# A change to a kernel

A Trainium2 kernel in Tile. Each change is traced through the code before it is run; then its result is given, and at the end why.

## The inputs

From the reference program:

~~~python
kernel_name = 'mk_macaron_d2_jaxref_r8_055f7f'
~~~

The reference program's inputs, by name, type and shape:

~~~text
L0_attn_x: float32 [4, 512, 128]
L0_attn_w_qkv: float32 [128, 384]
L0_attn_w_proj: float32 [128, 128]
L0_attn_b_proj: float32 [128]
L0_ffn_g1: float32 [128]
L0_ffn_Wq: float32 [128, 128]
L0_ffn_Wdkv: float32 [128, 64]
L0_ffn_Wuk: float32 [64, 128]
L0_ffn_Wuv: float32 [64, 128]
L0_ffn_Wo: float32 [128, 128]
L0_ffn_g2: float32 [128]
L0_ffn_gate_w: float32 [128, 8]
L0_ffn_w1: float32 [8, 128, 256]
L0_ffn_w2: float32 [8, 256, 128]
L1_attn_ln1_g: float32 [4, 128]
L1_attn_ln1_b: float32 [4, 128]
L1_attn_Wq: float32 [4, 128, 256]
L1_attn_bq: float32 [4, 256]
L1_attn_Wk: float32 [4, 128, 256]
L1_attn_bk: float32 [4, 256]
L1_attn_w_g: float32 [4, 256, 1]
L1_attn_Wp: float32 [4, 256, 256]
L1_attn_bp: float32 [4, 256]
L1_attn_Wf: float32 [4, 256, 128]
L1_attn_bf: float32 [4, 128]
L1_attn_ln2_g: float32 [4, 128]
L1_attn_ln2_b: float32 [4, 128]
L1_attn_W1: float32 [4, 128, 512]
L1_attn_b1: float32 [4, 512]
L1_attn_W2: float32 [4, 512, 128]
L1_attn_b2: float32 [4, 128]
L1_ffn_Wr: float32 [8, 128]
L1_ffn_Wqkv: float32 [8, 128, 384]
L1_ffn_Wo: float32 [8, 128, 128]
~~~

## The kernel

This version passes the check below. Parts that the changes do not touch are left out, as marked.

~~~python
from contextlib import ExitStack
import concourse.bass as bass
import concourse.tile as tile
from concourse import mybir
from concourse._compat import with_exitstack
from concourse.masks import make_causal_mask, make_identity
F32 = mybir.dt.float32
BF16 = mybir.dt.bfloat16
AF = mybir.ActivationFunctionType
ALU = mybir.AluOpType
AX = mybir.AxisListType
P = 128
B = 4
NC = 4
T = NC * P
NG = 4
NH = 16
HD = P // NH
GAP, LAG = 6, 2
NE = 8
FH = 2
KSEL = T // 8
NPAIR = NE // 2
DEPTH = 4
NROT = 64
HROT = NROT // 2
AT_T, AT_G, YG = P + NROT, P + NROT + 1, P + NROT + 1 + NE
NEG = -1.0e30
# ... lines 29 to 31 left out
def tile_macaron(ctx: ExitStack, tc: tile.TileContext, a: dict, out: bass.AP):
    nc = tc.nc
    const = ctx.enter_context(tc.tile_pool(name="const", bufs=1))
    small = ctx.enter_context(tc.tile_pool(name="small", bufs=4))
    psum = [
        ctx.enter_context(tc.tile_pool(name=f"ps{i}", bufs=1, space=bass.MemoryType.PSUM)) for i in range(8)
    ]
    free, clock = [0.0] * 8, [0.0]
    def bank(hold=1.6):
        i = min(range(8), key=lambda i: free[i])
        free[i] = max(free[i], clock[0]) + hold
        return psum[i].tile([P, T], F32, tag="bank", name="bank")
    def bank_kept():
        i = min(range(8), key=lambda i: free[i])
        free[i] = float("inf")
        def give():
            free[i] = clock[0] + 1.0
        return psum[i].tile([P, T], F32, tag="bank", name="sum"), give
    X = const.tile([P, B, NC, P], F32, name="X")
    Y = const.tile([P, B, NC, P], F32, name="Y")
    for b in range(B):
        nc.sync.dma_start(X[:, b], a["x"][b].rearrange("(c p) d -> p c d", p=P))
    def load(name, shape, src, eng=nc.scalar):
        t = const.tile(shape, F32, name=f"sb_{name}")
        eng.dma_start(t, src)
        return t
# ... lines 58 to 66 left out
    ident = const.tile([P, P], F32, name="ident")
    make_identity(nc, ident)
    ident_h = const.tile([P, P], BF16, name="ident_h")
    nc.vector.tensor_copy(ident_h, ident)
    causal = const.tile([P, T], F32, name="causal")
    nc.gpsimd.memset(causal, 0.0)
    make_causal_mask(nc, causal[:, T - P : T], mask_val=NEG)
    paired = const.tile([P, P], BF16, name="paired")
    make_causal_mask(nc, paired, mask_val=NEG)
    nc.gpsimd.memset(paired[KSEL:P, 0:KSEL], NEG)
    mhalf = const.tile([P, 8], F32, name="mhalf")
    nc.gpsimd.memset(mhalf, -0.5)
    ones = const.tile([P, T], F32, name="ones")
    nc.gpsimd.memset(ones, 1.0)
    zeros = const.tile([4, T], F32, name="zeros")
    nc.gpsimd.memset(zeros, 0.0)
    before = const.tile([P, NE, NE], F32, name="before")
# ... lines 84 to 92 left out
    slots = const.tile([P, KSEL], F32, name="slots")
    nc.gpsimd.iota(
        slots, pattern=[[1, KSEL]], base=1, channel_multiplier=0, allow_small_or_imprecise_dtypes=True
    )
    places = const.tile([P, T], F32, name="places")
# ... lines 98 to 100 left out
    mine = const.tile([P, NPAIR, NE], F32, name="mine")
    nc.gpsimd.memset(mine, 0.0)
    for r in range(NPAIR):
        for i in range(2):
            nc.gpsimd.memset(mine[i * KSEL : (i + 1) * KSEL, r, 2 * r + i : 2 * r + i + 1], 1.0)
    def in_turn(runs):
        t = 0
        while runs:
            for start, run in list(runs):
                if start <= t and next(run, 0) == 0:
                    runs.remove((start, run))
            t += 1
    def rsqrt(src, n):
        r = small.tile([P, 8], F32, name="r")
        nc.gpsimd.tensor_tensor(r[:, 0:n], src, mhalf[:, 0:n], op=ALU.pow)
        return r
    def moments(src, mv=None):
        mv = small.tile([P, NC, 2], F32, name="mv")
        for _ in moments_steps(src, mv):
            pass
        return mv
    def moments_steps(src, mv):
        st = small.tile([P, NC, 6], F32, name="st")
        for c in range(NC):
            nc.vector.bn_stats(st[:, c, :], src[:, c, :])
            if c == 1:
                yield
        for c in range(NC):
            nc.vector.bn_aggr(mv[:, c, :], st[:, c, :])
    def ln_stats(src, eps):
        mv = moments(src)
        v = small.tile([P, NC], F32, name="v")
        nc.gpsimd.tensor_scalar(v, mv[:, :, 1], eps, None, ALU.add)
        return mv, rsqrt(v, NC)
    def ln_apply(dst, src, stats):
        mv, r = stats
        for c in range(NC):
            nc.vector.tensor_scalar(
                dst[:, c, :], src[:, c, :], mv[:, c, 0:1], r[:, c : c + 1], ALU.subtract, ALU.mult
            )
    def layernorm(dst, src, eps):
        ln_apply(dst, src, ln_stats(src, eps))
    def transposed(src):
        ps = bank()
        for c in range(NC):
            nc.tensor.transpose(ps[:, c * P : (c + 1) * P], src[:, c, :], ident)
        return ps
    def by_chunk(ps):
        return ps.rearrange("p (c d) -> p c d", d=P)
    a_wq = a_wk = a_wv = a_wo = a_bo = m_wr = m_wqkv = m_wo = l_cols = l_rows = None
    def load_attention():
        nonlocal a_wq, a_wk, a_wv, a_wo, a_bo
        a_wq = load("a_wq", [P, P], a["a_wq"], nc.sync)
        a_wk = load("a_wk", [P, P], a["a_wk"], nc.sync)
        a_wv = load("a_wv", [P, P], a["a_wv"], nc.sync)
        a_wo = load("a_wo", [P, P], a["a_wo"], nc.sync)
        a_bo = load("a_bo", [P, P], a["a_bo"].partition_broadcast(P), nc.sync)
    def load_later():
        nonlocal m_wr, m_wqkv, m_wo, l_cols, l_rows
        m_wr = load("m_wr", [P, NE], a["m_wr"], nc.scalar)
        m_wqkv = load("m_wqkv", [P, NE, 3 * P], a["m_wqkv"].rearrange("e i j -> i e j"), nc.scalar)
        m_wo = load("m_wo", [P, NE, P], a["m_wo"].rearrange("e j i -> j e i"), nc.scalar)
        l_cols = load("l_cols", [P, DEPTH, COL_N], a["l_cols"], nc.scalar)
        l_rows = load("l_rows", [P, DEPTH, ROW_N], a["l_rows"].partition_broadcast(P), nc.scalar)
    def first_layer():
        with (
            tc.tile_pool(name="wp", bufs=2) as wp,
            tc.tile_pool(name="heads", bufs=1) as hp,
            tc.tile_pool(name="scratch", bufs=2, space=bass.MemoryType.DRAM) as dp,
        ):
            qAs = [hp.tile([P, NG, T], F32, name=f"qA{i}") for i in range(2)]
            kAs = [hp.tile([P, NG, T], F32, name=f"kA{i}") for i in range(2)]
            vAs = [hp.tile([P, NC, NH, 32], F32, name=f"vA{i}") for i in range(2)]
            for i in range(2):
                nc.vector.memset(qAs[i], 0.0)
                nc.gpsimd.memset(kAs[i][P - 32 : P], 0.0)
            for vA in vAs:
                nc.gpsimd.memset(vA, 0.0)
                split = vA.rearrange("p c (u s) k -> p (c u) s k", s=2)
                for i in range(2):
                    nc.gpsimd.memset(split[:, :, i, 16 * i + HD : 16 * i + 2 * HD], 1.0)
            mixed = set()
            def by_columns(ps, w, rhs, start=True, stop=True):
                for j in range(w.shape[-1] // 32):
                    nc.tensor.matmul(
                        ps[32 * j : 32 * j + 32, :],
                        lhsT=w[:, 32 * j : 32 * j + 32],
                        rhs=rhs,
                        start=start,
                        stop=stop,
                        skip_group_check=True,
                    )
            class Task:
                def __init__(self, part, b, k):
                    self.part, self.b, self.k = part, b, k
                    self.causal = part != "full"
                    if self.causal:
                        self.units = []
                        for g in range(0, NG, 2):
                            for pieces in ([(g, 3)], [(g, 2), (g, 0)], [(g, 1), (g + 1, 1)], [(g + 1, 2), (g + 1, 0)], [(g + 1, 3)]):
                                at, unit = 0, []
                                for h, c in pieces:
                                    unit.append((h, c, at, (c + 1) * P))
                                    at += (c + 1) * P
                                self.units.append(unit)
                    else:
                        self.units = [[(g, c, 0, T)] for g in range(NG) for c in range(NC)]
                    self.last = {g: n for n, unit in enumerate(self.units) for g, _, _, _ in unit}
                    i = k % 2
                    self.qA, self.kA, self.vA = qAs[i], kAs[i], vAs[i]
                    self.ready = False
                def prepare(self):
                    b = self.b
                    while self.part == "full" and (0, b) not in mixed:
                        yield
                    h = wp.tile([P, NC, P], F32, name="h")
                    hT = wp.tile([P, T], F32, name="hT", bufs=1)
                    mv = small.tile([P, NC, 2], F32, name="mv")
                    yield from moments_steps(X[:, b], mv)
                    var = mv[:, :, 1]
                    v = small.tile([P, 2 * NC], F32, name="v2")
                    nc.gpsimd.tensor_scalar(v[:, 0:NC], var, 1e-5, None, ALU.add)
                    if self.causal:
                        nc.gpsimd.tensor_scalar(v[:, NC : 2 * NC], var, 1.0 + 1e-6, 1e-11, ALU.mult, ALU.add)
                    n = 2 * NC if self.causal else NC
                    r = rsqrt(v[:, 0:n], n)
                    yield
                    eng = nc.gpsimd if self.k else nc.vector
                    for c in range(NC):
                        at = n - NC + c
                        eng.tensor_scalar(
                            h[:, c, :], X[:, b, c, :], mv[:, c, 0:1], r[:, at : at + 1], ALU.subtract, ALU.mult
                        )
                    yield
                    if self.part == "full":
                        nc.gpsimd.tensor_tensor(
                            X[:, b], X[:, b], a_bo.unsqueeze(1).to_broadcast([P, NC, P]), op=ALU.add
                        )
                        nc.scalar.copy(hT, transposed(h))
                        yield
                        wq, wk, self.wv, src = a_wq, a_wk, a_wv, hT
                    else:
# ... lines 243 to 250 left out
                        src = wp.tile([64, T], F32, name="cT", bufs=1)
# ... lines 252 to 257 left out
                    self.qC = wp.tile([P, T], F32, name="qC", bufs=1)
# ... lines 259 to 262 left out
                    self.kC = wp.tile([P, T], F32, name="kC", bufs=1)
                    nc.scalar.copy(self.kC, ps)
                    self.ready = True
                def spread(self, g, second=None):
                    q, k = nc.sync, second or nc.sync
                    wide = [4, NG, T]
                    if self.k > 1:
                        q.dma_start(self.qA[HD : P : 32, g, :], zeros[0:4, :])
                    for j in range(4):
                        r0 = 32 * j
                        q.dma_start(self.qA[r0 : r0 + HD, g, :], self.qC[r0 + HD * g : r0 + HD * g + HD, :])
                    k.dma_start(self.kA[0 : P - HD * g, g, :], self.kC[HD * g : P, :])
                    if g == NG - 1:
                        k.dma_start(self.kA[HD : P : 32, :, :], ones[0:4, :].unsqueeze(1).to_broadcast(wide))
                def values(self):
                    pv = bank()
                    for c in range(NC):
                        nc.tensor.matmul(
                            pv[:, c * P : (c + 1) * P],
                            lhsT=self.src[:, c * P : (c + 1) * P],
                            rhs=self.wv,
                            start=True,
                            stop=True,
                        )
                    dst = self.vA.rearrange("p c (u s) k -> p (c u) s k", s=2)
                    heads = pv.rearrange("p (u s d) -> p u s d", s=2, d=HD)
                    for i in range(2):
                        nc.scalar.copy(dst[:, :, i, 16 * i : 16 * i + HD], heads[:, :, i, :])
# ... lines 291 to 303 left out
                def divided(self, half, oU):
                    if half == 0:
                        self.o = wp.tile([P, NC, P], F32, name="o")
                    ps = transposed(oU.rearrange("p (c q) -> p c q", q=P))
                    both = ps.rearrange("p (a s k d) -> p a s k d", s=2, k=2, d=HD)
                    r = small.tile([P, NC * 4, 2], F32, name="rt")
# ... lines 310 to 316 left out
                def finish(self, half, oU):
# ... lines 318 to 322 left out
                    oT = wp.tile([P, T], F32, name="oT", bufs=1)
# ... lines 324 to 337 left out
            def step_background():
                if background:
                    clock[0] += 0.4
                    if next(background[0], 0) == 0:
                        background.pop(0)
                for run in list(beside):
                    if next(run, 0) == 0:
                        beside.remove(run)
            class Mixture:
                def __init__(self, task, tT, gates):
                    self.task, self.tT, self.gates = task, tT, gates
                    self.e, self.done, self.spread = 0, 0, {}
                    for e in range(3):
                        self.load(e)
                def load(self, e):
                    self.spread[e] = wp.tile([P, T], F32, name="spread", bufs=4)
                    nc.sync.dma_start(self.spread[e], self.gates[e].partition_broadcast(P))
                def hidden(self):
# ... lines 356 to 360 left out
                    th = wp.tile([P, T], F32, name="th")
                    nc.scalar.activation(th, ph, AF.Tanh, scale=0.5)
                    hid = wp.tile([P, T], F32, name="hid", bufs=5)
                    made.append((self, hid, halves[0]))
                    v = wp.tile([P, T], F32, name="v")
# ... lines 366 to 369 left out
                def combined(self, hid):
                    e, f = divmod(self.done, FH)
                    self.done += 1
                    if self.done == 1:
                        self.acc, self.give = bank_kept()
                    clock[0] += 0.85
                    last = self.done == FH * NE
                    by_columns(self.acc, f_w2[:, e, f, :], hid, self.done == 1, last)
                    if last:
                        beside.append(self.blend())
                def blend(self):
                    b = self.task.b
                    aT = wp.tile([P, T], F32, name="aT", bufs=1)
                    nc.scalar.copy(aT, self.acc)
                    self.give()
                    yield
                    ps = transposed(aT.rearrange("p (c q) -> p c q", q=P))
                    nc.vector.tensor_tensor(X[:, b], by_chunk(ps), X[:, b], ALU.add)
                    mixed.add((self.task.k // (2 * B), b))
            def one_hidden():
                if mixing:
                    mixing[0].hidden()
                    if mixing[0].e == FH * NE:
                        mixing.pop(0)
            def one_combined():
                if made and halves[0] - made[0][2] >= 3:
                    m, hid, _ = made.pop(0)
                    m.combined(hid)
            def attention(loads):
                units = [(t, unit) for t in tasks for unit in t.units]
                nm, es, acc, later = {}, {}, {}, []
                def first(t, c, w):
                    return T - w, NC - 1 - c if t.causal else c
# ... lines 403 to 415 left out
                def reduce_max(n, j, ps):
                    t, unit = units[n]
                    for g, c, at, w in unit:
                        if (t, g) not in nm:
                            nm[t, g] = small.tile([P, NC * 4], F32, name="nm")
                        dst = nm[t, g][:, 4 * c + j : 4 * c + j + 1]
                        src = ps[:, at : at + w]
                        if t.causal:
                            junk = wp.tile([P, T], F32, name="junk", bufs=1)
# ... lines 425 to 429 left out
                def place_maxima(t, g):
                    ps = bank()
                    nc.tensor.transpose(ps[0:16, 0:P], nm.pop((t, g)), ident)
                    mT = wp.tile([16, P], F32, name="mT")
                    nc.scalar.mul(mT, ps[0:16, 0:P], -1.0)
                    for c in range(NC):
                        nc.sync.dma_start(t.qA[HD : P : 32, g, c * P : (c + 1) * P], mT[4 * c : 4 * c + 4, :])
# ... lines 437 to 449 left out
                def exponent(n, j, ps):
                    if n not in es:
                        es[n] = wp.tile([P, 4, T], F32, name="e", bufs=3)
                    nc.scalar.activation(es[n][:, j, :], ps, AF.Exp)
                def mask(n, j):
                    for _, _, at, _ in units[n][1]:
                        e = es[n][:, j : j + 2, at : at + P]
                        nc.gpsimd.affine_select(
                            out=e,
                            in_=e,
                            pattern=[[0, 2], [1, P]],
                            compare_op=ALU.is_ge,
                            fill=0.0,
                            base=0,
                            channel_multiplier=-1,
                        )
                def products(n, part):
# ... lines 467 to 490 left out
                    if last:
                        oU = wp.tile([P, T], F32, name="oU")
# ... lines 493 to 535 left out
            def gates(task):
                b = task.b
                mv = small.tile([P, NC, 2], F32, name="mv")
                yield from moments_steps(Y[:, b], mv)
                v = small.tile([P, NC], F32, name="v")
# ... lines 541 to 545 left out
                h = wp.tile([P, NC, P], F32, name="h")
# ... lines 547 to 551 left out
                tT = wp.tile([P, T], F32, name="tT")
                nc.scalar.activation(tT, transposed(h), AF.Copy, scale=f_cols[:, 1:2])
                yield
                pl = bank()
                for c in range(NC):
                    nc.tensor.matmul(
                        pl[:, c * NE : (c + 1) * NE],
                        lhsT=tT[:, c * P : (c + 1) * P],
                        rhs=f_gate,
# ... lines 561 to 563 left out
                lg = wp.tile([P, NC, NE], F32, name="lg")
                nc.vector.tensor_copy(lg, pl[:, 0 : NC * NE].rearrange("p (c e) -> p c e", e=NE))
                mine = lg.unsqueeze(3).to_broadcast([P, NC, NE, NE])
                theirs = lg.unsqueeze(2).to_broadcast([P, NC, NE, NE])
                more = wp.tile([P, NC, NE, NE], F32, name="more", bufs=1)
                same = wp.tile([P, NC, NE, NE], F32, name="same", bufs=1)
# ... lines 570 to 572 left out
                nc.gpsimd.tensor_tensor(
                    same.rearrange("p c e f -> p c (e f)"),
                    same.rearrange("p c e f -> p c (e f)"),
                    before.rearrange("p e f -> p (e f)").unsqueeze(1).to_broadcast([P, NC, NE * NE]),
                    op=ALU.mult,
                )
                nc.gpsimd.tensor_tensor(more, more, same, op=ALU.add)
                top = wp.tile([P, NC], F32, name="top")
                nc.vector.tensor_reduce(top, lg, axis=AX.X, op=ALU.max)
                nc.vector.tensor_tensor(lg, lg, top.unsqueeze(2).to_broadcast([P, NC, NE]), ALU.subtract)
                yield
                yield
                rank = wp.tile([P, NC, NE], F32, name="rank")
                nc.vector.tensor_reduce(rank, more, axis=AX.X, op=ALU.add)
                ex = wp.tile([P, NC, NE], F32, name="ex")
                nc.scalar.activation(ex, lg, AF.Exp)
                yield
                yield
                comb = wp.tile([P, NC, NE], F32, name="comb")
                nc.vector.scalar_tensor_tensor(comb, rank, 1.5, ex, ALU.is_lt, ALU.mult)
                s = wp.tile([P, NC], F32, name="s")
                nc.vector.tensor_reduce(s, comb, axis=AX.X, op=ALU.add)
                nc.vector.tensor_scalar(s, s, 4.0, None, ALU.mult)
                rs = wp.tile([P, NC], F32, name="rs")
                nc.vector.reciprocal(rs, s)
                nc.vector.tensor_tensor(comb, comb, rs.unsqueeze(2).to_broadcast([P, NC, NE]), ALU.mult)
                yield
                ps = bank()
                for c in range(NC):
                    nc.tensor.transpose(ps[0:NE, c * P : (c + 1) * P], comb[:, c, :], ident)
                cT = wp.tile([NE, T], F32, name="gT")
                nc.scalar.copy(cT, ps[0:NE, :])
                away = dp.tile([NE, T], F32, name="away")
                nc.sync.dma_start(away, cT)
                mixing.append(Mixture(task, tT, away))
            parts = ["latent", "full", "latent"]
            tasks = [Task(part, b, B * i + b) for i, part in enumerate(parts) for b in range(B)]
            for t, before_t in zip(tasks, [None] + tasks):
                t.start = before_t.start + len(before_t.units) if before_t else 0
            for _ in tasks[0].prepare():
                pass
            for g in range(NG):
                tasks[0].spread(g, nc.scalar)
            tasks[0].values()
            attention({4: load_attention, 16: load_later})
            while background or beside or mixing or made:
                halves[0] += 1
                one_hidden()
                one_combined()
                step_background()
    def chosen_attention():
        with tc.tile_pool(name="moa", bufs=2) as wp, tc.tile_pool(name="top", bufs=1) as tp:
            m_yg = [tp.tile([P, NC, YG], F32, name=f"m_yg{b}") for b in range(B)]
            pl = bank()
            for b in range(B):
                yg = m_yg[b]
                nc.sync.dma_start(yg[:, :, P:AT_G], a["m_trig"].rearrange("(c p) j -> p c j", p=P))
                layernorm(yg[:, :, 0:P], X[:, b], 1e-5)
                yT = wp.tile([P, T], F32, name="yT")
                nc.scalar.copy(yT, transposed(yg[:, :, 0:P]))
                for c in range(NC):
                    at = c * 32 + b * NE
                    nc.tensor.matmul(
                        pl[:, at : at + NE], lhsT=yT[:, c * P : (c + 1) * P], rhs=m_wr, start=True, stop=True
                    )
            n = NC * 32
            ez = tp.tile([P, n], F32, name="ez")
            nc.scalar.activation(ez, pl[:, 0:n], AF.Abs)
            nc.scalar.activation(ez, ez, AF.Exp, scale=-1.0)
            gates = tp.tile([P, NC, 32], F32, name="gates")
            flat = gates.rearrange("p c r -> p (c r)")
            nc.vector.scalar_tensor_tensor(flat, pl[:, 0:n], 0.0, ez, ALU.is_ge, ALU.max)
            nc.vector.tensor_scalar(ez, ez, 1.0, None, ALU.add)
            nc.vector.reciprocal(ez, ez)
            nc.vector.tensor_tensor(flat, flat, ez, ALU.mult)
            pr = bank()
            for c in range(NC):
                nc.tensor.transpose(pr[0:32, c * P : (c + 1) * P], gates[:, c, :], ident)
            left = tp.tile([32, T], F32, name="sg")
            nc.vector.tensor_copy(left, pr[0:32, :])
            for b in range(B):
                nc.gpsimd.tensor_copy(m_yg[b][:, :, AT_G : AT_G + NE], gates[:, :, b * NE : (b + 1) * NE])
            for i in range(KSEL // 8):
                m8 = tp.tile([32, 8], F32, name="m8", bufs=2)
                nc.vector.max(m8, left)
                nxt = tp.tile([32, T], F32, name="left", bufs=2)
                nc.vector.match_replace(out=nxt, in_to_replace=m8, in_values=left, imm_value=-1.0)
                left = nxt
            sel = tp.tile([32, T], F32, name="sel")
            nc.vector.tensor_scalar(sel, left, 0.0, None, ALU.is_lt)
            slot = tp.tile([32, T], F32, name="slot")
            nc.vector.tensor_tensor_scan(slot, ones[0:32, :], sel, 0.0, ALU.mult, ALU.add)
            nc.vector.tensor_tensor(slot, slot, sel, ALU.mult)
            pt = bank()
            for c in range(NC):
                nc.tensor.transpose(pt[:, c * 32 : (c + 1) * 32], slot[:, c * P : (c + 1) * P], ident[0:32, 0:32])
            byt = tp.tile([P, NC, 32], F32, name="byt")
            nc.vector.tensor_copy(byt, pt[:, 0:n].rearrange("p (c r) -> p c r", c=NC))
            def stream(b):
                pick = wp.tile([P, NC, NE, KSEL], F32, name="pick")
                for c in range(NC):
                    at = byt[:, c, b * NE : (b + 1) * NE].unsqueeze(2).to_broadcast([P, NE, KSEL])
                    nc.vector.tensor_tensor(
                        pick[:, c], at, slots.unsqueeze(1).to_broadcast([P, NE, KSEL]), ALU.is_equal
                    )
                yield
                xs = wp.tile([P, NPAIR, YG], F32, name="xs")
                for k in range(2):
                    ps = bank().rearrange("p (i n) -> p i n", i=2)
                    for i in range(2):
                        r = 2 * k + i
                        for c in range(NC):
                            nc.tensor.matmul(
                                ps[:, i, 0:YG],
                                lhsT=pick[:, c, 2 * r : 2 * r + 2, :].rearrange("p e s -> p (e s)"),
                                rhs=m_yg[b][:, c, :],
                                start=(c == 0),
                                stop=(c == NC - 1),
                            )
                    (nc.scalar.copy if k else nc.vector.tensor_copy)(xs[:, 2 * k : 2 * k + 2, :], ps[:, :, 0:YG])
                    yield
                xg = wp.tile([P, T], F32, name="xg")
                nc.scalar.copy(xg, transposed(xs[:, :, 0:P]))
                own = small.tile([P, NPAIR, NE], F32, name="own")
                nc.gpsimd.tensor_tensor(own, xs[:, :, AT_G : AT_G + NE], mine, op=ALU.mult)
                gate = small.tile([P, NPAIR], F32, name="gate")
                nc.vector.tensor_reduce(gate, own, axis=AX.X, op=ALU.add)
                yield
                qk = wp.tile([P, NPAIR, 2, P], F32, name="qk")
                v = wp.tile([P, NPAIR, P], F32, name="v")
                for r in range(NPAIR):
                    ps = bank()
                    for i in range(2):
                        e = 2 * r + i
                        nc.tensor.matmul(
                            ps[i * KSEL : (i + 1) * KSEL, 0 : 3 * P],
                            lhsT=xg[:, e * KSEL : (e + 1) * KSEL],
                            rhs=m_wqkv[:, e, :],
                            start=True,
# ... lines 712 to 714 left out
                    halves = both[:, :, 0:NROT].rearrange("p k (h n) -> p k h n", h=2)
                    cos = xs[:, r, P : P + HROT].unsqueeze(1).unsqueeze(1).to_broadcast([P, 2, 2, HROT])
                    sin = xs[:, r, P + HROT : P + NROT].unsqueeze(1).to_broadcast([P, 2, HROT])
                    turned = qk[:, r, :, 0:NROT].rearrange("p k (h n) -> p k h n", h=2)
                    nc.vector.tensor_tensor(turned, halves, cos, ALU.mult)
                    other = wp.tile([P, 2, 2, HROT], F32, name="other")
                    nc.vector.scalar_tensor_tensor(other[:, :, 0, :], halves[:, :, 1, :], -1.0, sin, ALU.mult, ALU.mult)
                    nc.vector.tensor_tensor(other[:, :, 1, :], halves[:, :, 0, :], sin, ALU.mult)
                    nc.scalar.copy(qk[:, r, :, NROT:P], both[:, :, NROT:P])
                    nc.scalar.copy(v[:, r, :], ps[:, 2 * P : 3 * P])
                    nc.gpsimd.tensor_tensor(turned, turned, other, op=ALU.add)
                    yield
                qT = wp.tile([P, T], F32, name="qT")
                nc.scalar.copy(qT, transposed(qk[:, :, 0, :]))
                kT = wp.tile([P, T], F32, name="kT")
                nc.vector.tensor_copy(kT, transposed(qk[:, :, 1, :]))
# ... lines 731 to 736 left out
                nm = small.tile([P, NPAIR], F32, name="nmp")
                nc.vector.tensor_reduce(nm, by_chunk(pscore), axis=AX.X, op=ALU.max, negate=True)
                nc.vector.tensor_scalar(nm, nm, P**-0.5, None, ALU.mult)
                total = small.tile([P, NPAIR], F32, name="totalp")
                e_ = wp.tile([P, NPAIR, P], F32, name="e_")
                for r in range(NPAIR):
                    nc.scalar.activation(
                        e_[:, r, :],
                        pscore[:, r * P : (r + 1) * P],
                        AF.Exp,
                        bias=nm[:, r : r + 1],
                        scale=P**-0.5,
                        accum_out=total[:, r : r + 1],
                    )
                rt = small.tile([P, NPAIR], F32, name="rtp")
                nc.vector.reciprocal(rt, total)
                back = wp.tile([P, NPAIR, T], F32, name="back")
                for r in range(NPAIR):
# ... lines 755 to 758 left out
                eT = wp.tile([P, NPAIR, P], F32, name="eT")
# ... lines 760 to 766 left out
                av = wp.tile([P, T], F32, name="av")
                nc.scalar.copy(av, pav)
                yield
                pw = bank()
                for e in range(NE):
                    r0 = (e % 2) * KSEL
                    nc.tensor.matmul(
                        pw[r0 : r0 + KSEL, (e // 2) * P : (e // 2 + 1) * P],
                        lhsT=av[:, e * KSEL : (e + 1) * KSEL],
                        rhs=m_wo[:, e, :],
                        start=True,
                        stop=True,
                    )
                xp = wp.tile([P, NPAIR, P], F32, name="xp")
                nc.vector.tensor_tensor(xp, by_chunk(pw), rt.unsqueeze(2).to_broadcast([P, NPAIR, P]), ALU.mult)
                yield
                po = bank()
# ... lines 784 to 786 left out
                            po[:, c * P : (c + 1) * P],
                            lhsT=back[:, r, c * P : (c + 1) * P],
                            rhs=xp[:, r, :],
                            start=(r == 0),
                            stop=(r == NPAIR - 1),
                        )
                    if c % 2 == 1:
                        yield
                nc.vector.scalar_tensor_tensor(X[:, b], by_chunk(po), 0.5, X[:, b], ALU.mult, ALU.add)
            in_turn([(4 * b, stream(b)) for b in range(B)])
    def additive_attention():
        A = 2 * P
        with tc.tile_pool(name="add", bufs=2) as wp, tc.tile_pool(name="one", bufs=1) as hp:
            fold = hp.tile([P, P], F32, name="fold")
            nc.gpsimd.affine_select(
                out=fold,
                in_=ident,
                pattern=[[0, P]],
                compare_op=ALU.is_ge,
                fill=-1.0,
                base=P - 2,
                channel_multiplier=-1,
            )
            hs = [hp.tile([P, NC, P], F32, name=f"hs{b}") for b in range(B)]
            for b in range(B):
                nc.gpsimd.memset(hs[b][:, :, P - 1 : P], 1.0)
            ready = {}
            def weights(i):
                cols = l_cols[:, i, :]
                wqk = wp.tile([P, 2 * A], F32, name="wqk")
                nc.sync.dma_start(wqk, a["l_wqk"][i])
                bqk = wp.tile([P, 2 * A], F32, name="bqk")
                nc.sync.dma_start(bqk, a["l_bqk"][i])
                wpT = wp.tile([P, 2, A], F32, name="wpT")
                nc.sync.dma_start(wpT, a["l_wpT"][i].rearrange("(h p) n -> p h n", p=P))
                wfg = wp.tile([P, 2, P + 1], F32, name="wfg")
                nc.sync.dma_start(wfg, a["l_wfg"][i].rearrange("(h p) n -> p h n", p=P))
                w1 = wp.tile([P, 4 * P], F32, name="w1")
                nc.sync.dma_start(w1, a["l_w1"][i])
                w2 = wp.tile([P, 4, P], F32, name="w2")
                nc.sync.dma_start(w2, a["l_w2"][i].rearrange("(h p) n -> p h n", p=P))
                for _ in range(3):
                    yield
                L = wp.tile([P, P], F32, name="L")
# ... lines 831 to 834 left out
                wpf = wp.tile([P, 2, P], F32, name="wpf")
                ps = bank()
                for f in range(2):
                    for k in range(2):
# ... lines 839 to 844 left out
                        )
                nc.scalar.copy(wpf, ps[:, 0:A].rearrange("p (f n) -> p f n", f=2))
                yield
                bpw = wp.tile([P, 2, P], F32, name="bpw")
# ... lines 849 to 854 left out
                wa = wp.tile([P, A + P + 1], F32, name="wa")
                nc.vector.tensor_tensor(wa[:, 0:A], ps[:, 0:A], bqk[:, 0:A], ALU.add)
                wk = wp.tile([P, A], F32, name="wk")
# ... lines 858 to 864 left out
                wT = wp.tile([P, 4, P], F32, name="wT")
                nc.scalar.copy(wT, by_chunk(ps))
                nc.vector.tensor_tensor(
                    wT[:, :, P - 1], wT[:, :, P - 1], cols[:, COL_BQK : COL_BQK + 4], ALU.add
# ... lines 869 to 880 left out
                crow = wp.tile([P, P], F32, name="crow")
                nc.vector.tensor_tensor(crow, ps[:, 0:P], l_rows[:, i, ROW_BF : ROW_BF + P], ALU.add)
                ready[i] = wa, wk, wT, wpf, crow, w1, w2
            def stream(b):
# ... lines 885 to 887 left out
                for i in range(DEPTH):
# ... lines 889 to 892 left out
                    v = small.tile([P, NC], F32, name="v")
# ... lines 894 to 907 left out
                    hT = wp.tile([P, T], F32, name=f"hT{b}", bufs=1)
                    nc.scalar.copy(hT, transposed(h))
                    yield
                    ss = small.tile([P, NC, 2], F32, name="ss")
                    pq = wp.tile([P, NC, P + 1], F32, name="pq")
                    for c in range(NC):
# ... lines 914 to 917 left out
                        for k, ps in enumerate((pa, pb)):
                            sq = wp.tile([P, A], F32, name="sq")
# ... lines 920 to 925 left out
                    al = small.tile([P, NC], F32, name="al")
                    nc.vector.scalar_tensor_tensor(al, pq[:, :, P], 16**-0.5, rqk[:, :, 0], ALU.mult, ALU.mult)
                    asq = small.tile([P, NC], F32, name="asq")
                    nc.vector.tensor_tensor(asq, al, al, ALU.mult)
                    w = small.tile([P, NC], F32, name="w")
# ... lines 931 to 943 left out
                    u = small.tile([P, 1], F32, name="u")
                    nc.vector.tensor_copy(u, pn[:, NC : NC + 1])
                    n2 = small.tile([P, 1], F32, name="n2")
# ... lines 947 to 955 left out
                    g = small.tile([P, 2], F32, name="g")
                    nc.vector.tensor_scalar(g, pg[:, 0:2], rn[:, 0:1], None, ALU.mult)
                    wg = wp.tile([P, 2, P], F32, name="wg")
# ... lines 959 to 964 left out
                    mk = wp.tile([P, P], F32, name="mk")
# ... lines 966 to 981 left out
                    yield
                    mv = moments(y)
                    v = small.tile([P, NC], F32, name="v")
                    nc.gpsimd.tensor_scalar(v, mv[:, :, 1], 1e-6, None, ALU.add)
                    r = rsqrt(v, NC)
                    yield
                    h2 = wp.tile([P, NC, P], F32, name="h2")
                    for c in range(NC):
                        nc.vector.tensor_scalar(
                            h2[:, c, :], y[:, c, :], mv[:, c, 0:1], r[:, c : c + 1], ALU.subtract, ALU.mult
                        )
                    nc.gpsimd.tensor_tensor(
                        y, y, l_rows[:, i, ROW_B2 : ROW_B2 + P].unsqueeze(1).to_broadcast([P, NC, P]), op=ALU.add
                    )
                    yield
                    h2T = wp.tile([P, T], F32, name="h2T")
                    nc.scalar.activation(
                        h2T,
                        transposed(h2),
                        AF.Identity,
                        scale=cols[:, COL_G2 : COL_G2 + 1],
                        bias=cols[:, COL_B2 : COL_B2 + 1],
                    )
                    yield
                    hid = wp.tile([P, 4, T], F32, name="hid")
# ... lines 1007 to 1016 left out
                                lhsT=hid[:, f, c * P : (c + 1) * P],
                                rhs=w2[:, f, :],
                                start=(f == 0),
                                stop=(f == 3),
                            )
                        if c % 2 == 1:
                            yield
                    nc.vector.tensor_tensor(y, by_chunk(pm), y, ALU.add)
                nc.gpsimd.tensor_tensor(X[:, b], X[:, b], y, op=ALU.add)
            for _ in weights(0):
                pass
            STEPS = 23
            runs = [(STEPS // B * b, stream(b)) for b in range(B)]
            runs += [(STEPS * (i - 1) + 15, weights(i)) for i in range(1, DEPTH)]
            in_turn(runs)
    first_layer()
    chosen_attention()
    additive_attention()
    chosen_attention()
    for b in range(B):
        nc.sync.dma_start(out[b].rearrange("(c p) d -> p c d", p=P), X[:, b])
def _layout(np, inputs):
    f32 = np.float32
    def get(name):
        return np.asarray(inputs[name])
    d = {"x": get("L0_attn_x")}
    d["f_cols"] = np.stack([get("L0_ffn_g1"), get("L0_ffn_g2")], axis=1)
    d["f_wq"] = get("L0_ffn_Wq")
    d["f_wdkv"] = get("L0_ffn_Wdkv")
    d["f_wuk"] = get("L0_ffn_Wuk")
    d["f_wuv"] = get("L0_ffn_Wuv")
    d["f_wo"] = get("L0_ffn_Wo")
    d["f_gate"] = get("L0_ffn_gate_w")
    d["f_w1"] = get("L0_ffn_w1")
    d["f_w2"] = get("L0_ffn_w2")
    w = get("L0_attn_w_qkv")
    d["a_wq"] = w[:, 0:P]
    d["a_wk"] = w[:, P : 2 * P]
    d["a_wv"] = w[:, 2 * P : 3 * P]
    d["a_wo"] = get("L0_attn_w_proj")
    d["a_bo"] = get("L0_attn_b_proj")
    d["m_wr"] = get("L1_ffn_Wr").T
    d["m_wqkv"] = get("L1_ffn_Wqkv")
    half = NROT // 2
    d["m_wo"] = get("L1_ffn_Wo")
    freq = (f32(1.0) / f32(10000.0) ** (np.arange(half, dtype=f32) * f32(2.0) / f32(NROT))).astype(f32)
    ang = np.arange(T, dtype=f32)[:, None] * freq
    sin, cos = np.sin(ang), np.cos(ang)
    d["m_trig"] = np.concatenate([cos, sin, np.arange(T, dtype=f32)[:, None]], axis=1)
    d["l_wqk"] = np.concatenate([get("L1_attn_Wq"), get("L1_attn_Wk")], axis=2)
    bqk = np.concatenate([get("L1_attn_bq"), get("L1_attn_bk")], axis=1)
    d["l_bqk"] = np.zeros((DEPTH, P, 4 * P), f32)
    d["l_bqk"][:, P - 1, :] = bqk
    d["l_wpT"] = get("L1_attn_Wp").transpose(0, 2, 1)
    d["l_wfg"] = np.concatenate([get("L1_attn_Wf"), get("L1_attn_w_g")], axis=2)
    d["l_w1"] = get("L1_attn_W1")
    d["l_w2"] = get("L1_attn_W2")
    d["l_rows"] = np.concatenate(
        [get(f"L1_attn_{n}").reshape(DEPTH, -1) for n in ("bf", "b2")], axis=1
    )
    cols = [get(f"L1_attn_{n}")[:, None, :] for n in ("ln1_g", "ln1_b", "ln2_g", "ln2_b")]
    cols += [get("L1_attn_bp").reshape(DEPTH, 2, P), get("L1_attn_b1").reshape(DEPTH, 4, P), bqk.reshape(DEPTH, 4, P)]
    d["l_cols"] = np.concatenate(cols, axis=1).transpose(2, 0, 1)
    return {n: np.ascontiguousarray(v, dtype=f32) for n, v in d.items()}
def kernel(**inputs):
    import numpy as np
    import concourse.bacc as bacc
    from concourse.bass_utils import run_bass_kernel_spmd
    nc = bacc.Bacc("TRN2", target_bir_lowering=False, num_devices=1)
    arrays, aps = {}, {}
    for name, v in _layout(np, inputs).items():
        arrays[f"in_{name}_dram"] = v
        aps[name] = nc.dram_tensor(f"in_{name}_dram", v.shape, mybir.dt.from_np(v.dtype), kind="ExternalInput").ap()
    out = nc.dram_tensor("out_0_dram", (B, T, P), F32, kind="ExternalOutput").ap()
    with tile.TileContext(nc) as tc:
        tile_macaron(tc, aps, out)
    r = run_bass_kernel_spmd(nc, [arrays], core_ids=[0])
    return r.results[0]["out_0_dram"]
~~~

## The check

Each version is built for the chip and then run in the instruction-level simulator with its race detector on. The run must end, and the outputs must be finite and agree with the reference within bounds. A version can fail by a data race, a semaphore race, a deadlock, NaN or inf, wrong values, a read of memory that it has not written, or a refusal by the build. The simulator fills memory that was never written with NaN and refuses most reads of bytes that still belong to an earlier tile. Tile gives a tile its slot at its first write; tiles of one tag take their slots in the order in which the code first writes them, while other ready work may be reordered; a deadlock over slots is found when the kernel is built.

## Change 1, to the kernel above

~~~diff
--- before.py
+++ after.py
@@ -162,12 +162,13 @@
         m_wo = load("m_wo", [P, NE, P], a["m_wo"].rearrange("e j i -> j e i"), nc.scalar)
         l_cols = load("l_cols", [P, DEPTH, COL_N], a["l_cols"], nc.scalar)
         l_rows = load("l_rows", [P, DEPTH, ROW_N], a["l_rows"].partition_broadcast(P), nc.scalar)
-    def first_layer():
+    def first_layer(opened, picked):
         with (
             tc.tile_pool(name="wp", bufs=2) as wp,
-            tc.tile_pool(name="heads", bufs=1) as hp,
             tc.tile_pool(name="scratch", bufs=2, space=bass.MemoryType.DRAM) as dp,
+            ExitStack() as streaming,
         ):
+            hp = streaming.enter_context(tc.tile_pool(name="heads", bufs=1))
             qAs = [hp.tile([P, NG, T], F32, name=f"qA{i}") for i in range(2)]
             kAs = [hp.tile([P, NG, T], F32, name=f"kA{i}") for i in range(2)]
             vAs = [hp.tile([P, NC, NH, 32], F32, name=f"vA{i}") for i in range(2)]
@@ -615,63 +616,98 @@
                 tasks[0].spread(g, nc.scalar)
             tasks[0].values()
             attention({4: load_attention, 16: load_later})
+            streaming.close()
+            top = opened()
+            choosing = choice(list(range(B - 1)), lambda b: (1, b) in mixed, top, picked)
             while background or beside or mixing or made:
                 halves[0] += 1
                 one_hidden()
                 one_combined()
                 step_background()
-    def chosen_attention():
-        with tc.tile_pool(name="moa", bufs=2) as wp, tc.tile_pool(name="top", bufs=1) as tp:
-            m_yg = [tp.tile([P, NC, YG], F32, name=f"m_yg{b}") for b in range(B)]
-            pl = bank()
-            for b in range(B):
-                yg = m_yg[b]
-                nc.sync.dma_start(yg[:, :, P:AT_G], a["m_trig"].rearrange("(c p) j -> p c j", p=P))
-                layernorm(yg[:, :, 0:P], X[:, b], 1e-5)
-                yT = wp.tile([P, T], F32, name="yT")
-                nc.scalar.copy(yT, transposed(yg[:, :, 0:P]))
-                for c in range(NC):
-                    at = c * 32 + b * NE
-                    nc.tensor.matmul(
-                        pl[:, at : at + NE], lhsT=yT[:, c * P : (c + 1) * P], rhs=m_wr, start=True, stop=True
-                    )
-            n = NC * 32
-            ez = tp.tile([P, n], F32, name="ez")
-            nc.scalar.activation(ez, pl[:, 0:n], AF.Abs)
-            nc.scalar.activation(ez, ez, AF.Exp, scale=-1.0)
-            gates = tp.tile([P, NC, 32], F32, name="gates")
-            flat = gates.rearrange("p c r -> p (c r)")
-            nc.vector.scalar_tensor_tensor(flat, pl[:, 0:n], 0.0, ez, ALU.is_ge, ALU.max)
-            nc.vector.tensor_scalar(ez, ez, 1.0, None, ALU.add)
-            nc.vector.reciprocal(ez, ez)
-            nc.vector.tensor_tensor(flat, flat, ez, ALU.mult)
-            pr = bank()
+                next(choosing, 0)
+        return top, picked, choosing
+    def choice(batches, done, top, picked):
+        R = NE * len(batches)
+        n = NC * R
+        ygs = [top.tile([P, NC, YG], F32, name=f"m_yg{b}") for b in batches]
+        for yg in ygs:
+            nc.sync.dma_start(yg[:, :, P:AT_G], a["m_trig"].rearrange("(c p) j -> p c j", p=P))
+        pl = None
+        for i, b in enumerate(batches):
+            while not done(b):
+                yield
+            if pl is None:
+                pl, give = bank_kept()
+            yg = ygs[i]
+            mv = small.tile([P, NC, 2], F32, name="mv")
+            yield from moments_steps(X[:, b], mv)
+            v = small.tile([P, NC], F32, name="v")
+            nc.gpsimd.tensor_scalar(v, mv[:, :, 1], 1e-5, None, ALU.add)
+            r = rsqrt(v, NC)
+            yield
+            ln_apply(yg[:, :, 0:P], X[:, b], (mv, r))
+            yield
+            yield
+            yT = top.tile([P, T], F32, name=f"yT{len(batches)}", bufs=min(2, len(batches)))
+            nc.scalar.copy(yT, transposed(yg[:, :, 0:P]))
+            yield
             for c in range(NC):
-                nc.tensor.transpose(pr[0:32, c * P : (c + 1) * P], gates[:, c, :], ident)
-            left = tp.tile([32, T], F32, name="sg")
-            nc.vector.tensor_copy(left, pr[0:32, :])
-            for b in range(B):
-                nc.gpsimd.tensor_copy(m_yg[b][:, :, AT_G : AT_G + NE], gates[:, :, b * NE : (b + 1) * NE])
-            for i in range(KSEL // 8):
-                m8 = tp.tile([32, 8], F32, name="m8", bufs=2)
-                nc.vector.max(m8, left)
-                nxt = tp.tile([32, T], F32, name="left", bufs=2)
-                nc.vector.match_replace(out=nxt, in_to_replace=m8, in_values=left, imm_value=-1.0)
-                left = nxt
-            sel = tp.tile([32, T], F32, name="sel")
-            nc.vector.tensor_scalar(sel, left, 0.0, None, ALU.is_lt)
-            slot = tp.tile([32, T], F32, name="slot")
-            nc.vector.tensor_tensor_scan(slot, ones[0:32, :], sel, 0.0, ALU.mult, ALU.add)
-            nc.vector.tensor_tensor(slot, slot, sel, ALU.mult)
-            pt = bank()
-            for c in range(NC):
-                nc.tensor.transpose(pt[:, c * 32 : (c + 1) * 32], slot[:, c * P : (c + 1) * P], ident[0:32, 0:32])
-            byt = tp.tile([P, NC, 32], F32, name="byt")
-            nc.vector.tensor_copy(byt, pt[:, 0:n].rearrange("p (c r) -> p c r", c=NC))
+                at = c * R + i * NE
+                nc.tensor.matmul(
+                    pl[:, at : at + NE], lhsT=yT[:, c * P : (c + 1) * P], rhs=m_wr, start=True, stop=True
+                )
+        yield
+        g = len(batches)
+        ez = top.tile([P, n], F32, name=f"ez{g}")
+        nc.scalar.activation(ez, pl[:, 0:n], AF.Abs)
+        nc.scalar.activation(ez, ez, AF.Exp, scale=-1.0)
+        yield
+        gates = top.tile([P, NC, R], F32, name=f"gates{g}")
+        flat = gates.rearrange("p c r -> p (c r)")
+        nc.vector.scalar_tensor_tensor(flat, pl[:, 0:n], 0.0, ez, ALU.is_ge, ALU.max)
+        give()
+        nc.vector.tensor_scalar(ez, ez, 1.0, None, ALU.add)
+        nc.vector.reciprocal(ez, ez)
+        nc.vector.tensor_tensor(flat, flat, ez, ALU.mult)
+        yield
+        pr = bank()
+        for c in range(NC):
+            nc.tensor.transpose(pr[0:R, c * P : (c + 1) * P], gates[:, c, :], ident)
+        left = top.tile([R, T], F32, name=f"sg{g}")
+        nc.vector.tensor_copy(left, pr[0:R, :])
+        for i in range(len(batches)):
+            nc.gpsimd.tensor_copy(ygs[i][:, :, AT_G : AT_G + NE], gates[:, :, i * NE : (i + 1) * NE])
+        yield
+        for i in range(KSEL // 8):
+            m8 = top.tile([R, 8], F32, name=f"m8{g}", bufs=2)
+            nc.vector.max(m8, left)
+            nxt = top.tile([R, T], F32, name=f"left{g}", bufs=2)
+            nc.vector.match_replace(out=nxt, in_to_replace=m8, in_values=left, imm_value=-1.0)
+            left = nxt
+            yield
+        sel = top.tile([R, T], F32, name=f"sel{g}")
+        nc.vector.tensor_scalar(sel, left, 0.0, None, ALU.is_lt)
+        slot = top.tile([R, T], F32, name=f"slot{g}")
+        nc.vector.tensor_tensor_scan(slot, ones[0:R, :], sel, 0.0, ALU.mult, ALU.add)
+        yield
+        nc.vector.tensor_tensor(slot, slot, sel, ALU.mult)
+        yield
+        pt = bank()
+        for c in range(NC):
+            nc.tensor.transpose(pt[:, c * R : (c + 1) * R], slot[:, c * P : (c + 1) * P], ident[0:R, 0:R])
+        byt = top.tile([P, NC, R], F32, name=f"byt{g}")
+        nc.vector.tensor_copy(byt, pt[:, 0:n].rearrange("p (c r) -> p c r", c=NC))
+        for i, b in enumerate(batches):
+            picked[b] = ygs[i], byt[:, :, i * NE : (i + 1) * NE]
+    def chosen_attention(top, picked, choosing):
+        with tc.tile_pool(name="moa", bufs=2) as wp:
             def stream(b):
+                while b not in picked:
+                    yield
+                yg, byt = picked[b]
                 pick = wp.tile([P, NC, NE, KSEL], F32, name="pick")
                 for c in range(NC):
-                    at = byt[:, c, b * NE : (b + 1) * NE].unsqueeze(2).to_broadcast([P, NE, KSEL])
+                    at = byt[:, c, :].unsqueeze(2).to_broadcast([P, NE, KSEL])
                     nc.vector.tensor_tensor(
                         pick[:, c], at, slots.unsqueeze(1).to_broadcast([P, NE, KSEL]), ALU.is_equal
                     )
@@ -685,7 +721,7 @@
                             nc.tensor.matmul(
                                 ps[:, i, 0:YG],
                                 lhsT=pick[:, c, 2 * r : 2 * r + 2, :].rearrange("p e s -> p (e s)"),
-                                rhs=m_yg[b][:, c, :],
+                                rhs=yg[:, c, :],
                                 start=(c == 0),
                                 stop=(c == NC - 1),
                             )
@@ -793,8 +829,9 @@
                     if c % 2 == 1:
                         yield
                 nc.vector.scalar_tensor_tensor(X[:, b], by_chunk(po), 0.5, X[:, b], ALU.mult, ALU.add)
-            in_turn([(4 * b, stream(b)) for b in range(B)])
-    def additive_attention():
+            runs = [(0, choosing), (0, choice([B - 1], lambda b: True, top, picked))]
+            in_turn(runs + [(4 * b, stream(b)) for b in range(B)])
+    def additive_attention(opened, picked):
         A = 2 * P
         with tc.tile_pool(name="add", bufs=2) as wp, tc.tile_pool(name="one", bufs=1) as hp:
             fold = hp.tile([P, P], F32, name="fold")
@@ -810,7 +847,7 @@
             hs = [hp.tile([P, NC, P], F32, name=f"hs{b}") for b in range(B)]
             for b in range(B):
                 nc.gpsimd.memset(hs[b][:, :, P - 1 : P], 1.0)
-            ready = {}
+            ready, finished = {}, set()
             def weights(i):
                 cols = l_cols[:, i, :]
                 wqk = wp.tile([P, 2 * A], F32, name="wqk")
@@ -1023,16 +1060,32 @@
                             yield
                     nc.vector.tensor_tensor(y, by_chunk(pm), y, ALU.add)
                 nc.gpsimd.tensor_tensor(X[:, b], X[:, b], y, op=ALU.add)
+                finished.add(b)
             for _ in weights(0):
                 pass
             STEPS = 23
             runs = [(STEPS // B * b, stream(b)) for b in range(B)]
             runs += [(STEPS * (i - 1) + 15, weights(i)) for i in range(1, DEPTH)]
-            in_turn(runs)
-    first_layer()
-    chosen_attention()
-    additive_attention()
-    chosen_attention()
+            top = opened()
+            choosing = choice(list(range(B - 1)), lambda b: b in finished, top, picked)
+            last = runs[B - 1][1]
+            ended = []
+            def to_the_end():
+                yield from last
+                ended.append(1)
+            def chosen_beside():
+                for _ in choosing:
+                    if ended:
+                        return
+                    yield
+            runs[B - 1] = (runs[B - 1][0], to_the_end())
+            in_turn(runs + [(STEPS * DEPTH, chosen_beside())])
+        return top, picked, choosing
+    for half in (first_layer, additive_attention):
+        with ExitStack() as until_chosen:
+            def opened():
+                return until_chosen.enter_context(tc.tile_pool(name="top", bufs=1, side="right"))
+            chosen_attention(*half(opened, {}))
     for b in range(B):
         nc.sync.dma_start(out[b].rearrange("(c p) d -> p c d", p=P), X[:, b])
 def _layout(np, inputs):
~~~

### Trace

1. The hunks in order.
 - `first_layer(opened, picked)`: pool `heads` moves into `ExitStack() as streaming`, opened after `wp` and `scratch`.
 - End of `first_layer`: `streaming.close()`, `top = opened()`, and a generator `choosing` over batches 0..2 that is stepped once per drain trip.
 - `choice`: the old top half of `chosen_attention` as a generator. It has R = 24 or 8 rows, tags suffixed 3 or 1, and `pl` from `bank_kept()`.
 - `chosen_attention(top, picked, choosing)`: streams wait for `b in picked`. The runs are `choosing`, `choice([3])`, and the streams at 0, 4, 8 and 12. Pool `wp` keeps `bufs=2`.
 - `additive_attention`: adds `finished`, a `choosing` run started at 92, and `to_the_end`, which stops it.
 - Driver: two halves, each with a `top` pool on the right side.

2. Pools. Does the early close of `heads` break the stack order? It is the last pool opened on its side before `top`, and `top` uses `side="right"`, so `wp` and `scratch` can close after it. All uses of `qAs`, `kAs` and `vAs` are traced before `attention(...)` returns. Leftover background work is `finish`, `blend` and `gates`, whose printed lines use `wp` tiles. `finish` and `divided` are partly left out. Nothing printed fails here.

3. Shapes. For three batches n = 4*24 = 96, `pl[:, at:at+NE]` ends at 3*24+16+8 = 96, and `pr[0:24]`, `ident[0:24, 0:24]` and `byt` [P, 4, 24] agree. For one batch R = 8 and n = 32. Each matmul into `pl` is `start=True, stop=True` on its own columns, so clearing bits in the bank loses no partial sum. The GpSimd copy into `ygs` reads `gates` in SBUF, which is legal.

4. Names. `m_yg0..2` and `m_yg3` do not collide, and `yT3` has two slots. `left3` has two slots, and each trip reads the previous tile and writes the next. Columns P..AT_G, 0..P and AT_G.. of `yg` are all written before `picked[b]` is set. The deferred generators close over `done` and `picked` of their own half. `X[:, b]` is read only after `mixed.add` or `finished.add` in trace order, and Tile orders the data from there.

5. Step count of `choice` after the last `done(b)`. The yields are `moments_steps` 1, after `rsqrt` 1, after `ln_apply` 2, after `yT` 1, after the loop 1, after `ez` 1, after `flat` 1, after `left` 1, eight match rounds 8, after the scan 1, and after the product 1. That is 19 yields before `picked` is filled.

6. First half. Does `choosing` end near t = 0 of `chosen_attention`? Batch 3's mixture needs FH*NE = 16 trips of `one_combined` after batch 2's, plus the blend. At least 16 of the 19 steps fall in the drain, leaving at most three. Stream 0 then starts at t = 3 at the latest, stream 1 at 4 and stream 2 at 8. Stream 3 waits for `choice([3])`, near 19. The spacing that the two-slot `wp` relied on mostly survives.

7. Second half. Streams start at `STEPS // B * b` = 0, 5, 10, 15. The body of `stream` is partly left out, but all four run the same body, so batch 2 finishes about five steps before batch 3. `chosen_beside` returns once `ended` is set. So `choosing` gets about five of its 19 steps after `done(2)`, and about 14 remain for `chosen_attention`.

8. Consequence in `in_turn`. Streams 0, 1 and 2 become eligible at t = 0, 4 and 8, and all spin on `while b not in picked`. Batches 0..2 are entered into `picked` in one loop at about t = 14. From there s0, s1 and s2 move in lockstep, traced s0, s1, s2 at each t. Before the change they were four steps apart: s0 did `pick`, k0, k1, `xg`, r0..r3 at t = 0..7, so its r3 reads of `xs` came before s2 began at 8.

9. Slots of `xs` (two). s0 and s1 take them, and s2's `xs` needs s0's released. s0's readers include `cos = xs[:, r, ...]` and `sin` at r = 3. The slot wait is harmless only if s0 can reach r = 3 without s2.

10. Banks, each `bufs=1`, under plain rotation over eight, numbering the calls:
 - 1-3 are k0 of s0, s1, s2.
 - 4-6 are k1.
 - 7-9 are the `xg` transposes.
 - 10-12 are r0, 13-15 r1, 16-18 r2, leaving out the `pt` bank that `choice([3])` takes among them.
 - 19 is s0 r3, with `pt` left out.

 Call 3 is s2's k0 tile. It is freed only after its copy into s2's `xs`, which waits for s0's r = 3 reads. Call 19 lands on the bank of calls 3 and 11, and its tile's first write comes after call 3's tile is released. So s0 r3 waits for s2 k0, which waits for s2's `xs` slot, which waits for s0 r3. This is a cycle. Reordering ready work does not open it, because first writes of one tag keep code order.

11. Does the real bank choice avoid that? `clock[0]` is not advanced in the printed lines after `first_layer`, while each `bank()` adds 1.6. By now the other banks stand far above the clock. `give()` sets `free[i] = clock[0] + 1.0`, so a returned bank is the minimum for many calls, and the second kept bank behaves alike. With one or two banks reused repeatedly, s0's r-loop tiles queue behind s2's k0 and k1 even sooner. The cycle holds there too.

12. Could `pick` loosen it? s2's `pick` waits for s0's k1 matmuls. With only one returned bank, s0 k1 already sits behind s2 k0, a second cycle of the same kind. Nothing printed raises `bufs` for `pick` or `xs`.

13. Weighing. No unordered access appears, since Tile sets the waits. The fault met first is the slot cycle in the second `chosen_attention`, found at build. It follows from the stop at `ended` and the shared `picked` moment, and depends little on unseen lines. The forecast is a deadlock.

Verdict before the run: it deadlocks (chance of passing: 12 in 100).

### Result

The version deadlocked.

~~~text
DeadlockException: Deadlock detected!
Tile bank_15077 (needed by I-15078, InstMatmult from kernel.py::721) is waiting for a slot of tag 'bank' (without tag= or offset=, a tile's tag is its name) of pool 'ps0' (bufs=1); all of that tag's slots are held by bank_15053.
Tile xs_15052 (needed by I-15062, InstTensorCopy from kernel.py::728) is waiting for a slot of tag 'xs' (without tag= or offset=, a tile's tag is its name) of pool 'moa' (bufs=2); all of that tag's slots are held by xs_15030, xs_15041.
Tile bank_15113 (needed by I-15114, InstMatmult from kernel.py::146) is waiting for a slot of tag 'bank' (without tag= or offset=, a tile's tag is its name) of pool 'ps1' (bufs=1); all of that tag's slots are held by bank_15087.
If the tiles on a line above must be live at the same time, raise bufs= for their tag or give some of them another tag.
  line 1144, in kernel: with tile.TileContext(nc) as tc:
~~~

## Trying a fix

Steps 8, 9 and 11 found it: `xs_15052` waits behind `xs_15030` and `xs_15041` in `moa`, while `bank_15077` and `bank_15113` queue in `ps0` and `ps1` behind `bank_15053` and `bank_15087`. A repair can restore the spacing between streams that one late `picked` removes.

~~~diff
--- before.py
+++ after.py
@@ -701,7 +701,8 @@
             picked[b] = ygs[i], byt[:, :, i * NE : (i + 1) * NE]
     def chosen_attention(top, picked, choosing):
+        past = set()
         with tc.tile_pool(name="moa", bufs=2) as wp:
             def stream(b):
-                while b not in picked:
+                while b not in picked or (b > 0 and b - 1 not in past):
                     yield
                 yg, byt = picked[b]
@@ -793,4 +794,5 @@
                     )
                 yield
+                past.add(b)
                 eT = wp.tile([P, NPAIR, P], F32, name="eT")
                 nc.vector.tensor_copy(eT, by_chunk(transposed(e_)))
~~~

Each stream now starts only after the one before it has reached `eT`, behind the printed reads of `xs`. So when stream 2 asks for an `xs` slot, stream 0's reads are already traced, even with two banks in turn. No tile or space is added, and stream 0 always starts, so the waits end. The risks are left-out readers of `xs` after `eT`, and a bank order in `additive_attention` that shifts because `give()` uses a stale clock. Chance of passing: 82 in 100.

The patched version passed the check.

The run confirms that the build ends and the check passes; the patched version was not run on a chip. The patch cures the fault but adds more order than needed: from the printed yields, neighbouring streams start at least nine turns apart in both halves, where four stood before change 1, which gives up overlap. Readers of `xs` after `eT` remain a guess at left-out lines. `give()` still uses the stale clock, another place to mend.

## Why change 1 failed

The deciding rule is in the message: a first write waits for a slot of its tag. It closes a cycle when the slot's holder is still to be read by work traced later that itself needs a bank which the waiting stream holds. Before change 1, the offsets `4 * b` put the third stream's start eight turns after the first's, whose r = 3 part was traced one turn earlier.

On a chip. The build stops while the instructions are being ordered, so no program exists and nothing reaches a chip.

The trace in hindsight. The verdict of a deadlock was right. Steps 8, 9 and 11 decided it: shared `picked` moment, two `xs` slots, few banks in rotation. The count of 19 yields in step 5 holds.

Step 10 says "Call 19 lands on the bank of calls 3 and 11"; under the real bank choice the wait on `ps0` already comes at a k-part matmul, I-15078, and the next bank wait listed is at a transpose.

Step 6 says the spacing "mostly survives". By its own bounds of 3 and 8, the third stream's `xs` is written at 9 and the first's r = 3 may come as late as 10, so those bounds alone do not show that the old margin is kept there. The patched version spaces the streams in both halves, so its pass does not show which half failed.

Step 12's `pick` cycle is not listed in the message. Step 7 rested on the partly left-out `stream`.

To carry over. When fixed start offsets of generators give way to a shared ready condition, check whether several are released together, and compare how many are then live with the `bufs` of tiles held across many steps and with the banks the allocator really reuses.
